# A change to a kernel

A Trainium2 kernel in raw Bass. Each change is traced through the code before it is run; then its result is given, and at the end why.

## The inputs

The reference program's inputs, by name, type and shape:

~~~text
L0_attn_x: float32 [4, 1024, 256]
L0_attn_q_w: float32 [256, 256]
L0_attn_k_w: float32 [256, 256]
L0_attn_v_w: float32 [256, 256]
L0_attn_q_b: float32 [256]
L0_attn_k_b: float32 [256]
L0_attn_v_b: float32 [256]
L0_attn_out_w: float32 [256, 256]
L0_attn_out_b: float32 [256]
L0_ffn_ln1_w: float32 [256]
L0_ffn_ln2_w: float32 [256]
L0_ffn_Wq: float32 [256, 256]
L0_ffn_Wk: float32 [256, 256]
L0_ffn_Wv: float32 [256, 256]
L0_ffn_Wo: float32 [256, 256]
L0_ffn_A: float32 [256, 16]
L0_ffn_B: float32 [16, 1024]
L0_ffn_W_in_base: float32 [1024, 256]
L0_ffn_W_up_base: float32 [1024, 256]
L0_ffn_W_down: float32 [256, 1024]
~~~

## The kernel

This version passes the check below. Parts that the changes do not touch are left out, as marked.

~~~python
from contextlib import ExitStack
import numpy as np
import concourse.bass as bass
from concourse import mybir
F32 = mybir.dt.float32
BF16 = mybir.dt.bfloat16
F32R = mybir.dt.float32r
ALU = mybir.AluOpType
ACT = mybir.ActivationFunctionType
AX = mybir.AxisListType
P = 128
B, S, D = 4, 1024, 256
H, HD = 16, 16
F = 1024
R = 16
KC = D // P
FC = F // P
CH = 512
CT = CH // P
HALVES = S // CH
GH = 4
GROUPS = B * H // GH
GD = GH * HD
NG = H // GH
ST = S // P
VW = 32
PARTS = 3
Q_PARTS = [0, 0, 1, 1, 0, 2]
K_PARTS = [0, 1, 0, 1, 2, 0]
SROWS = HD * len(Q_PARTS)
AROWS = SROWS + 2
SETS = 3
# ... lines 33 to 37 left out
AHEAD = 2
LN_EPS, RMS_EPS = 1e-5, 1e-6
MOD_SCALE = 0.1
MASKED = -1e30
class Program:
    def __init__(self, nc, ctx, a, out):
        self.nc, self.ctx, self.a, self.out = nc, ctx, a, out
    def sb(self, name, shape, dt=F32, ctx=None):
        return (ctx or self.ctx).enter_context(self.nc.sbuf_tensor(name, shape, dt))
    def ps(self, name, shape, ctx, dt=F32):
        return ctx.enter_context(self.nc.psum_tensor(name, shape, dt))
    def sem(self, name):
        return self.ctx.enter_context(self.nc.semaphore(name))
def build(nc, a, out):
    with ExitStack() as ctx:
        p = Program(nc, ctx, a, out)
        p.q_scr = [nc.dram_tensor(f"q_scr{n}", (PARTS, B * D, S), BF16, kind="Internal").ap() for n in range(2)]
        p.k_scr = [nc.dram_tensor(f"k_scr{n}", (PARTS, B * D, S), BF16, kind="Internal").ap() for n in range(2)]
        p.v_scr = [nc.dram_tensor(f"v_scr{n}", (GROUPS, S, GH * VW), F32, kind="Internal").ap() for n in range(2)]
        p.att_scr = [nc.dram_tensor(f"att_scr{n}", (GROUPS, S, GD), F32, kind="Internal").ap() for n in range(2)]
        p.u_scr = nc.dram_tensor("u_scr", (B * S, D), F32, kind="Internal").ap()
        p.zT_scr = nc.dram_tensor("zT_scr", (D, B * S), F32, kind="Internal").ap()
        p.ident = p.sb("ident", [P, P])
        p.ident_bf = p.sb("ident_bf", [P, P], BF16)
# ... lines 62 to 72 stand in the diff
                attention(p, 1, causal=True, behind=weights)
            feed_forward(p, weights)
def constants(p):
# ... lines 76 to 87 stand in the diff
            nc.gpsimd.memset(p.ident_bf[:], 0.0).then_inc(zeroed, 1)
            nc.gpsimd.memset(p.causal[:], 0.0).then_inc(zeroed, 1)
# ... lines 90 to 99 left out
def wait_apart(p, eng, sem, value):
    eng.wait_ge(sem, value)
# ... lines 102 to 107 stand in the diff
                     vout[:, :, hg * GH:(hg + 1) * GH, :].rearrange("p t h c -> p t (h c)")).then_inc(stored, 16)
def project_rope(p):
    nc, a = p.nc, p.a
    with ExitStack() as ctx:
        def sb(name, shape, dt=F32):
            return p.sb("r_" + name, shape, dt, ctx)
        def sem(name):
            return p.sem("r_" + name)
        NAMES = ("v", "q", "qr", "k", "kr")
        w = sb("w", [P, len(NAMES), KC, D])
        w_half = [sb(f"w_{n}", [P, len(NAMES), KC, D], F32R) for n in ("hi", "lo")]
# ... lines 119 to 126 left out
        xnT = [[sb(f"xnT_{n}{h}", [P, KC, CH], F32R) for n in ("hi", "lo")] for h in range(2)]
# ... lines 128 to 131 left out
        parts = [sb(f"parts{u}", [P, PARTS, CH], BF16) for u in range(2 * KC)]
        vout = [sb(f"v{h}", [P, CT, H, VW]) for h in range(2)]
        t_ps = p.ps("r_t_ps", [P, KC, CH], ctx)
        pair_ps = [p.ps(f"r_pair_ps{u}", [P, 2, CH], ctx) for u in range(2)]
        v_ps = p.ps("r_v_ps", [P, CT, D], ctx)
        w_in, hi_made, lo_made = sem("w_in"), sem("w_hi_made"), sem("w_lo_made")
        stats_done, mv_done, sd_done, rstd_done, xn_done = (sem(n) for n in ("stats_done", "mv_done", "sd_done", "rstd_done", "xn_done"))
        t_done, hi_done, lo_done, pair_done = sem("t_done"), sem("hi_done"), sem("lo_done"), sem("pair_done")
# ... lines 140 to 145 stand in the diff
        UB = UC * HALVES
        N_LOADS = 4
        HALF_PAIRS = ((0, 0), (0, 1), (1, 0))
        def chunk(b, h):
            return b * HALVES + h
        def unit(b, h, u):
            return b * UB + (h * UC + u)
# ... lines 153 to 158 left out
        with nc.Block() as block:
            @block.sync
            def _(sp):
                for u in range(UC):
# ... lines 163 to 178 stand in the diff
                    wait_apart(p, sp, vout_free[h], 16 * NG * (B + 1))
            @block.gpsimd
            def _(pool):
# ... lines 182 to 191 left out
                def step(this, turned, normed):
                    for u in range(UC):
                        add(*this, u)
                        if u:
                            last_part(*this, u - 1)
                    last_part(*this, UC - 1)
                for j in range(len(NAMES)):
                    pool.wait_ge(hi_made, j + 1)
# ... lines 200 to 205 stand in the diff
            @block.scalar
            def _(act):
                for j, n in enumerate(NAMES):
                    act.dma_start(w[:, j, :, :], rows_in(a["w_" + n])).then_inc(w_in, 16)
                for t, n in ((bias, "qk_bias"), (vbias, "v_bias"), (cos, "cos"), (sin, "sin")):
                    act.dma_start(t[:], a[n]).then_inc(w_in, 16)
                def root(b, h):
                    act.wait_ge(mv_done, CT * (chunk(b, h) + 1))
                    nc.scalar.activation(sd[h][:], mv[h][:, :, 1], ACT.Sqrt, bias=p.eps[:, 0:1]).then_inc(sd_done, 1)
                def round_turned(b, h):
                    act.wait_ge(t_done, chunk(b, h) + 1 + AHEAD)
# ... lines 217 to 226 left out
                def step(this, turned, normed):
                    if normed:
                        root(*normed)
                    for u in range(UC):
                        if u == 2 and turned:
                            round_turned(*turned)
                        first_part(*this, u)
                        if u:
                            second_part(*this, u - 1)
                    second_part(*this, UC - 1)
                root(0, 0)
                root(0, 1)
                act.wait_ge(w_in, 16 * (N_LOADS + len(NAMES)))
                for j in range(len(NAMES)):
                    nc.scalar.copy(w_half[0][:, j, :, :], w[:, j, :, :]).then_inc(hi_made, 1)
                round_turned(0, 0)
                steps(act, step)
            @block.vector
            def _(dve):
# ... lines 246 to 308 left out
                normalize(0, 1)
                rest_turned(0, 0)
                for load in range(2, len(p.x_in)):
                    dve.wait_ge(p.x_in[load], 16)
                dve.wait_ge(w_in, 16 * (N_LOADS + len(NAMES)))
                dve.wait_ge(v_ones, 2)
                steps(dve, step)
            @block.tensor
            def _(pe):
# ... lines 318 to 325 left out
                def step(this, turned, normed):
# ... lines 327 to 336 left out
                    for u in range(UC):
# ... lines 338 to 341 left out
                        for j in range(2):
                            name = 1 + 2 * (u // KC) + j
                            for kc in range(KC):
                                for i, (wh, xh) in enumerate(HALF_PAIRS):
                                    last = nc.tensor.matmul(pair_ps[u % 2][:, j, :], w_half[wh][:, name, kc, m * P:(m + 1) * P], xnT[h][xh][:, kc, :],
                                                            start=kc == 0 and i == 0, stop=kc == KC - 1 and i == 2)
                        last.then_inc(pair_done, 1)
                pe.sem_inc(t_done, AHEAD)
# ... lines 350 to 366 stand in the diff
        o_sb = sb("o", [P, S])
        rden = sb("rden", [P, ST * GH])
        o_out = sb("oout", [P, ST * GH, HD])
# ... lines 370 to 376 stand in the diff
        o_copied, rden_done, stored = sem("o_copied"), sem("rden_done"), sem("stored")
        LOADS = 2 * len(Q_PARTS) + 1
# ... lines 379 to 385 stand in the diff
        RG = SCORES + 2
# ... lines 387 to 392 left out
        for kt in range(ST):
# ... lines 394 to 418 left out
            return ring[number % 2]
# ... lines 420 to 433 stand in the diff
                        sp.dma_start(qa[s][SROWS + j:SROWS + j + 1, :, :].rearrange("o h (t q) -> o (h t) q", q=P),
                                     neg_max[:, j, :]).then_inc(neg_in, 16)
                def store(g, units_before):
                    wait_apart(p, sp, ring_free, units_before + 1 + AHEAD)
                    sp.dma_start(att_scr[bass.ds(g, 1), :, :].rearrange("o (t p) c -> p (o t) c", p=P),
                                 o_out[:].rearrange("p (t h) c -> p t (h c)", h=GH)).then_inc(stored, 16)
                def body(g, k, more, where):
# ... lines 441 to 452 stand in the diff
                        body(i * SETS + k, k, True, place)
                for g in range((GROUPS - SETS) // SETS * SETS, GROUPS - 1):
                    body(g, g % SETS, g + SETS < GROUPS, last_place if g == GROUPS - 2 else place)
                store(GROUPS - 1, END)
# ... lines 457 to 467 stand in the diff
                    if heads[0] == 0 and kt >= 2:
                        act.wait_ge(pv_done, ADDS * g + add_no[kt - 2, HALVES - 1] + 1)
# ... lines 470 to 542 left out
            def _(pe):
# ... lines 544 to 576 left out
                def keys_by_queries(g, s, n):
# ... lines 578 to 580 left out
                    for c, lo, hi in banks_of(kt):
# ... lines 582 to 589 stand in the diff
                        last.then_inc(s_full, 1)
# ... lines 591 to 604 left out
                def body(g, k, i, units):
# ... lines 606 to 624 left out
                    steps(g + 1, (k + 1) % SETS, 0, TURN, (g, k), between(False))
# ... lines 626 to 632 stand in the diff
                turn_max(0, SCORES, slot(SCORES), SCORES)
                pe.wait_ge(loaded[1], 16 * LOADS)
# ... lines 635 to 647 left out
def load_attention(sp, scr, b, h, att, loaded):
    for hg in range(NG):
        sp.dma_start(att[:, :, hg * GD:(hg + 1) * GD],
# ... lines 651 to 666 stand in the diff
        u = [sb(f"u{h}", [P, CT, D]) for h in range(2)]
        z = [sb(f"z{h}", [P, CT, D]) for h in range(2)]
        zT = [sb(f"zT{h}", [P, KC, CH]) for h in range(2)]
        stats = [[sb(f"stats{j}{h}", [P, CT, 6]) for h in range(2)] for j in range(2)]
        mv = [[sb(f"mv{j}{h}", [P, CT, 2]) for h in range(2)] for j in range(2)]
        scaled, square = [sb(f"scaled{h}", [P, CT]) for h in range(2)], [sb(f"square{h}", [P, CT]) for h in range(2)]
# ... lines 673 to 675 left out
        parts = [sb(f"parts{k}", [P, PARTS, CH], BF16) for k in range(2 * KC)]
        vout = [sb(f"v{h}", [P, CT, H, VW]) for h in range(2)]
        attT_ps = p.ps("f_attT_ps", [P, KC, CH], ctx)
# ... lines 679 to 686 stand in the diff
# ... lines 687 to 690 left out
        part_done = [sem(f"part{n}_done") for n in range(PARTS)]
        v_done, v_copied = sem("v_done"), sem("v_copied")
        parts_free = [sem(f"parts_free{k}") for k in range(2 * KC)]
        vout_free = [sem(f"vout_free{h}") for h in range(2)]
        u_free = [sem(f"u_free{h}") for h in range(2)]
# ... lines 696 to 702 stand in the diff
            return b * UB + (h * UC + i)
        def steps(eng, step):
# ... lines 705 to 709 left out
        with nc.Block() as block:
            @block.sync
            def _(sp):
                def load(b, h):
                    wait_apart(p, sp, att_turned, chunk(b, h) + 1)
                    load_attention(sp, p.att_scr[0], b, h, att[h], att_in[h])
                def step(b, h, ahead):
                    n = chunk(b, h)
                    if ahead:
                        load(*ahead)
                    wait_apart(p, sp, u_done, CT * (n + 1))
                    sp.dma_start(p.u_scr[bass.ds(n * CH, CH), :].rearrange("(t p) c -> p t c", p=P), u[h][:]).then_inc(u_free[h], 16)
                    wait_apart(p, sp, zT_done, n + 2)
                    sp.dma_start(p.zT_scr[:, bass.ds(n * CH, CH)].rearrange("(k p) t -> p k t", p=P), zT[h][:]).then_inc(zT_free[h], 16)
                    wait_apart(p, sp, v_copied, n + 2)
                    store_v(sp, p.v_scr[1], b, h, vout[h], vout_free[h])
                    for i in range(UC):
                        m = i % KC
                        scr = (p.q_scr if i < KC else p.k_scr)[1]
                        wait_apart(p, sp, part_done[2], unit(b, h, i) + 1 + AHEAD)
                        sp.dma_start(scr[:, bass.ds(b * D + m * P, P), h * CH:(h + 1) * CH].rearrange("a r t -> r a t"),
                                     parts[i][:]).then_inc(parts_free[i], 16)
                for i in range(UC):
                    sp.sem_inc(parts_free[i], 16)
                for h in range(2):
# ... lines 735 to 750 stand in the diff
                    wait_apart(p, sp, vout_free[h], 16 * NG * (B + 1))
                    wait_apart(p, sp, u_free[h], 16 * (B + 1))
                    wait_apart(p, sp, zT_free[h], 16 * (B + 1))
            @block.gpsimd
            def _(pool):
# ... lines 756 to 764 left out
                def step(b, h, norms, front):
                    if norms:
                        residual(*norms)
                    last_parts(b, h, range(UC))
                for h in range(2):
                    nc.gpsimd.memset(vout[h][:], 1.0).then_inc(v_ones, 1)
                pool.sem_inc(part_done[2], AHEAD)
                residual(0, 0)
# ... lines 773 to 782 stand in the diff
# ... lines 783 to 830 left out
            def _(dve):
# ... lines 832 to 892 left out
                dve.sem_inc(v_copied, 1)
# ... lines 894 to 910 stand in the diff
                def turn(ps, src, done):
                    for kc in range(KC):
# ... lines 913 to 930 left out
                def step(b, h, norms, front):
# ... lines 932 to 941 left out
                    for i in range(UC):
# ... lines 943 to 947 left out
                        last.then_inc(unit_done, 1)
                    if front:
# ... lines 950 to 960 stand in the diff
        def sb(name, shape, dt=F32, ctx=lasting):
            return p.sb("g_" + name, shape, dt, ctx)
        self.p = p
        shapes = {"gate": [P, KC, F], "up": [P, KC, F], "down": [P, FC, D], "a": [P, KC, P]}
        self.hi = {n: sb(f"hi_{n}", shape, F32R) for n, shape in shapes.items()}
        self.lo = {n: sb(f"lo_{n}", shape, F32R) for n, shape in shapes.items()}
# ... lines 967 to 980 stand in the diff
            instruction.then_inc(self.stepped, 1)
            pool.wait_ge(self.stepped, self.steps)
# ... lines 983 to 995 left out
        for kc in range(KC):
            step(nc.gpsimd.tensor_scalar(whole[:, kc * P:(kc + 1) * P], self.a[:, kc, :, :].rearrange("p r c -> p (r c)"), self.ln2[:, kc:kc + 1], None, ALU.mult))
        self.split(step, "a", whole[:, 0:KC * P])
        rep, rest, part = whole[:, 0:F], whole[:, F:2 * F], self.b_part
# ... lines 1000 to 1005 left out
        step(nc.gpsimd.tensor_tensor(part[2][:], rest, part[1][:], ALU.subtract))
        for j in range(PARTS):
# ... lines 1008 to 1013 stand in the diff
        step(self.p.nc.gpsimd.tensor_tensor(lo, whole, hi.bitcast(F32), ALU.subtract))
    def products(self, name):
        hi, lo = self.hi[name], self.lo[name]
        return ((hi, 0), (hi, 1), (lo, 0))
def feed_forward(p, w):
    nc = p.nc
    with ExitStack() as ctx:
        def sb(name, shape, dt=F32):
# ... lines 1022 to 1041 stand in the diff
        gate_ps = [p.ps(f"g_gate_ps{j}", [P, CH], ctx) for j in range(2)]
# ... lines 1043 to 1049 stand in the diff
        gate_done, up_done, silu_done, product_done, hi_done, hidden_done = (
            sem(n) for n in ("gate_done", "up_done", "silu_done", "product_done", "hi_done", "hidden_done"))
# ... lines 1052 to 1058 stand in the diff
            return b * HALVES + h
        def chunks(eng, step):
# ... lines 1061 to 1064 left out
            step((B - 1, 1), None)
# ... lines 1066 to 1087 stand in the diff
                for h in range(2):
                    wait_apart(p, sp, result_free[h], 16 * (B + 1))
            @block.gpsimd
# ... lines 1091 to 1104 stand in the diff
                        pool.wait_ge(mn_done, tile + 1 + CT)
                        nc.gpsimd.tensor_tensor(result[h][:, t, :], tile_of(p.x_all, tile), m[:, t, :], ALU.add).then_inc(result_done, 1)
# ... lines 1107 to 1110 left out
            @block.scalar
# ... lines 1112 to 1136 stand in the diff
                            z_hi(*following)
                        gate(*this, f)
                        if f:
                            round_hidden(*this, f - 1)
                        if f == FC - 2 and following:
                            turned(*following)
                    round_hidden(*this, FC - 1)
                    if following:
                        modulate(*following)
# ... lines 1146 to 1152 stand in the diff
                chunks(act, step)
            @block.vector
            def _(dve):
                def modulate(b, h):
# ... lines 1157 to 1167 stand in the diff
                    dve.wait_ge(modh_second, 3 * n + 3)
                    nc.vector.tensor_tensor(parts[Q3, :], modh_rest[Q3, :], modh_mid[Q3, :], ALU.subtract).then_inc(modh_packed, 1)
                def step(this, following):
                    b, h = this
                    c = chunk(b, h)
                    for f in range(FC):
                        n = c * FC + f
# ... lines 1175 to 1184 stand in the diff
                        nc.vector.tensor_tensor(m[:, tiles, :], down_ps[:, tiles, :], u[h][:, tiles, :], ALU.add).then_inc(m_done, 1)
# ... lines 1186 to 1202 left out
            def _(pe):
# ... lines 1204 to 1223 left out
                def step(this, following):
                    b, h = this
                    c = chunk(b, h)
                    for f in range(FC):
# ... lines 1228 to 1231 left out
                        for kc in range(KC):
# ... lines 1233 to 1239 stand in the diff
                    if following:
# ... lines 1241 to 1265 left out
    rows = np.arange(P) % half
# ... lines 1267 to 1273 left out
    for rep, part in enumerate(B_PARTS):
# ... lines 1275 to 1310 left out
~~~

## The check

Each version is built for the chip and then run in the instruction-level simulator with its race detector on. The run must end, and the outputs must be finite and agree with the reference within bounds. A version can fail by a data race, a semaphore race, a deadlock, NaN or inf, wrong values, a read of memory that it has not written, or a refusal by the build. The simulator fills memory that was never written with NaN and refuses most reads of bytes that still belong to an earlier tile. The race detector takes semaphore waits and drains, with what follows from them, as order. Queue order serves between TensorE's matmuls and transposes, except in the row-tile case below; on another engine it does not order a compute instruction's write after an earlier compute instruction's read, whatever the distance. It also counts as data races, when nothing orders them, two engines on one PSUM bank and 32-partition quadrant, reads included; two matmuls from different row tiles of one tiling mode into one bank and quadrant; and two Pool instructions in which different Q7 cores both read or both write the same 16 partitions, the cores being counted from each operand's start partition. A wait on an engine's compute instruction covers its earlier compute instructions. Most reads of SBUF or PSUM bytes last written under another tensor's name are refused, padding included.

## Change 1, to the kernel above

~~~diff
--- before.py
+++ after.py
@@ -62,11 +62,17 @@
         p.causal = p.sb("causal", [P, 2, P], BF16)
         p.eps = p.sb("eps", [P, 2])
         p.x_all = p.sb("x_all", [P, B * ST, D])
+        p.qa = [p.sb(f"q{s}", [P, GH, S], BF16) for s in range(SETS)]
+        p.ka = [p.sb(f"k{s}", [P, GH, S], BF16) for s in range(SETS)]
+        p.va = [p.sb(f"v{s}", [P, ST, GH, VW]) for s in range(SETS)]
+        p.loaded = [[p.sem(f"loaded{n}_{s}") for s in range(SETS)] for n in range(2)]
         p.waits_apart = p.sem("waits_apart")
         constants(p)
         project_rope(p)
-        attention(p, 0, causal=False)
-        project_ffn(p)
+        with ExitStack() as lasting:
+            inputs = ProjectionInputs(p, lasting)
+            attention(p, 0, causal=False, behind=inputs)
+            project_ffn(p, inputs)
         with ExitStack() as lasting:
             with ExitStack() as passing:
                 weights = FfnWeights(p, lasting, passing)
@@ -76,12 +82,16 @@
     nc = p.nc
     x_rows = [(h * CH, (h + 1) * CH) for h in range(HALVES)] + [(b * S, (b + 1) * S) for b in range(1, B)]
     p.x_in = [p.sem(f"x_in{n}") for n in range(len(x_rows))]
+    def load_x(sp, n):
+        lo, hi = x_rows[n]
+        sp.dma_start(p.x_all[:, lo // P:hi // P, :], p.a["x"][lo:hi, :].rearrange("(t p) c -> p t c", p=P)).then_inc(p.x_in[n], 16)
+    p.load_x = load_x
     zeroed, shaped = p.sem("const_zeroed"), p.sem("constants_shaped")
     with nc.Block() as block:
         @block.sync
         def _(sp):
-            for n, (lo, hi) in enumerate(x_rows):
-                sp.dma_start(p.x_all[:, lo // P:hi // P, :], p.a["x"][lo:hi, :].rearrange("(t p) c -> p t c", p=P)).then_inc(p.x_in[n], 16)
+            for n in range(HALVES):
+                load_x(sp, n)
         @block.gpsimd
         def _(pool):
             nc.gpsimd.memset(p.ident[:], 0.0).then_inc(zeroed, 1)
@@ -102,6 +112,13 @@
     eng.sem_inc(p.waits_apart, 1)
 def rows_in(w):
     return w.rearrange("(k p) n -> p k n", p=P)
+def load_group(p, sp, layer, g, s):
+    rows = bass.ds(g * GD, GD)
+    for j in range(len(Q_PARTS)):
+        for t, scr, part in ((p.qa[s], p.q_scr[layer], Q_PARTS[j]), (p.ka[s], p.k_scr[layer], K_PARTS[j])):
+            sp.dma_start(t[j * HD:(j + 1) * HD, :, :], scr[part, rows, :].rearrange("(h d) t -> d h t", d=HD)).then_inc(p.loaded[layer][s], 16)
+    sp.dma_start(p.va[s][:].rearrange("p t h c -> p t (h c)"),
+                 p.v_scr[layer][bass.ds(g, 1), :, :].rearrange("o (t p) c -> p (o t) c", p=P)).then_inc(p.loaded[layer][s], 16)
 def store_v(sp, scr, b, h, vout, stored):
     for hg in range(NG):
         sp.dma_start(scr[bass.ds(b * NG + hg, 1), h * CH:(h + 1) * CH, :].rearrange("o (t p) c -> p (o t) c", p=P),
@@ -140,6 +157,7 @@
         cos_done, sin_done, sum_done, rest_done = sem("cos_done"), sem("sin_done"), sem("sum_done"), sem("rest_done")
         part_done = [sem(f"part{n}_done") for n in range(PARTS)]
         v_done, v_copied, v_ones = sem("v_done"), sem("v_copied"), sem("v_ones")
+        ones_set = sem("ones_set")
         parts_free = [sem(f"parts_free{u}") for u in range(2 * KC)]
         vout_free = [sem(f"vout_free{h}") for h in range(2)]
         UC = 2 * KC
@@ -163,16 +181,28 @@
                     sp.sem_inc(parts_free[u], 16)
                 for h in range(HALVES):
                     sp.sem_inc(vout_free[h], 16 * NG)
-                with sp.Fori(0, B) as b:
+                sp.wait_ge(w_in, 16 * len(NAMES))
+                for n in range(HALVES, len(p.x_in)):
+                    p.load_x(sp, n)
+                def store(b, h):
+                    wait_apart(p, sp, v_copied, chunk(b, h) + 2)
+                    store_v(sp, p.v_scr[0], b, h, vout[h], vout_free[h])
+                    for u in range(UC):
+                        m = u % KC
+                        scr = (p.q_scr if u < KC else p.k_scr)[0]
+                        wait_apart(p, sp, part_done[2], unit(b, h, u) + 1 + AHEAD)
+                        sp.dma_start(scr[:, bass.ds(b * D + m * P, P), h * CH:(h + 1) * CH].rearrange("a r t -> r a t"),
+                                     parts[u][:]).then_inc(parts_free[u], 16)
+                with sp.Fori(0, B - 1) as b:
                     for h in range(HALVES):
-                        wait_apart(p, sp, v_copied, chunk(b, h) + 2)
-                        store_v(sp, p.v_scr[0], b, h, vout[h], vout_free[h])
-                        for u in range(UC):
-                            m = u % KC
-                            scr = (p.q_scr if u < KC else p.k_scr)[0]
-                            wait_apart(p, sp, part_done[2], unit(b, h, u) + 1 + AHEAD)
-                            sp.dma_start(scr[:, bass.ds(b * D + m * P, P), h * CH:(h + 1) * CH].rearrange("a r t -> r a t"),
-                                         parts[u][:]).then_inc(parts_free[u], 16)
+                        store(b, h)
+                for u in range(UC):
+                    sp.wait_ge(parts_free[u], 16 * (HALVES + 1))
+                for h in range(HALVES):
+                    sp.wait_ge(vout_free[h], 16 * NG * 2)
+                for h in range(HALVES):
+                    load_group(p, sp, 0, h, h)
+                    store(B - 1, h)
                 for u in range(UC):
                     wait_apart(p, sp, parts_free[u], 16 * (B * HALVES + 1))
                 for h in range(HALVES):
@@ -200,6 +230,9 @@
                     nc.gpsimd.tensor_tensor(w_half[1][:, j, :, :], w[:, j, :, :], w_half[0][:, j, :, :].bitcast(F32), ALU.subtract).then_inc(lo_made, 1)
                 for h in range(2):
                     nc.gpsimd.memset(vout[h][:], 1.0).then_inc(v_ones, 1)
+                for s in range(SETS):
+                    nc.gpsimd.memset(p.ka[s][SROWS:AROWS, :, :], 1.0).then_inc(ones_set, 1)
+                    pool.wait_ge(ones_set, s + 1)
                 pool.sem_inc(sum_done, AHEAD)
                 pool.sem_inc(part_done[2], AHEAD)
                 steps(pool, step)
@@ -350,17 +383,14 @@
                 turn(0, 0)
                 pe.wait_ge(lo_made, len(NAMES))
                 steps(pe, step)
-def attention(p, layer, causal, behind=None):
+def attention(p, layer, causal, behind):
     nc = p.nc
-    q_scr, k_scr, v_scr, att_scr = p.q_scr[layer], p.k_scr[layer], p.v_scr[layer], p.att_scr[layer]
+    qa, ka, va, loaded, att_scr = p.qa, p.ka, p.va, p.loaded[layer], p.att_scr[layer]
     with ExitStack() as ctx:
         def sb(name, shape, dt=F32):
             return p.sb(f"a{layer}_" + name, shape, dt, ctx)
         def sem(name):
             return p.sem(f"a{layer}_" + name)
-        qa = [sb(f"q{s}", [AROWS, GH, S], BF16) for s in range(SETS)]
-        ka = [sb(f"k{s}", [AROWS, GH, S], BF16) for s in range(SETS)]
-        va = [sb(f"v{s}", [P, ST, GH, VW]) for s in range(SETS)]
         probs = [sb(f"p{j}", [P, GH, S]) for j in range(2)]
         row_max = [sb(f"rmax{s}", [P, GH, ST]) for s in range(SETS)]
         neg_max = sb("negmax", [GH * ST, 2, P], BF16)
@@ -370,7 +400,6 @@
         ring = [p.ps(f"a{layer}_ring{j}", [P, S], ctx) for j in range(2)]
         s_ps = [p.ps(f"a{layer}_s{j}", [P, CH], ctx) for j in range(2)]
         o_ps = p.ps(f"a{layer}_o_ps", [P, S], ctx)
-        loaded, ones_set = [sem(f"loaded{s}") for s in range(SETS)], sem("ones_set")
         ring_full, ring_free = sem("ring_full"), sem("ring_free")
         neg_hi_done, neg_in = sem("neg_hi_done"), sem("neg_in")
         s_full, exp_done, pv_done = sem("s_full"), sem("exp_done"), sem("pv_done")
@@ -379,7 +408,7 @@
         STEPS = ST * GH
         TURN = 2 * GH
         SCORES = GH * ST
-        LEAD = 12 if causal else 6
+        LEAD = 16 if causal else 6
         SCORED_AT = STEPS - LEAD
         MAX_AT = SCORED_AT + (2 if causal else 0)
         OUT_AT = GH + 2
@@ -420,14 +449,6 @@
         with nc.Block() as block:
             @block.sync
             def _(sp):
-                def load(g, s):
-                    rows = bass.ds(g * GD, GD)
-                    for j in range(len(Q_PARTS)):
-                        for t, scr, part in ((qa[s], q_scr, Q_PARTS[j]), (ka[s], k_scr, K_PARTS[j])):
-                            sp.dma_start(t[j * HD:(j + 1) * HD, :, :],
-                                         scr[part, rows, :].rearrange("(h d) t -> d h t", d=HD)).then_inc(loaded[s], 16)
-                    sp.dma_start(va[s][:].rearrange("p t h c -> p t (h c)"),
-                                 v_scr[bass.ds(g, 1), :, :].rearrange("o (t p) c -> p (o t) c", p=P)).then_inc(loaded[s], 16)
                 def place_max(units_before, s):
                     wait_apart(p, sp, ring_free, units_before + 1 + AHEAD)
                     for j in range(2):
@@ -441,12 +462,12 @@
                     place_max(START + g * RG + where["max", 0], (k + 1) % SETS)
                     if more:
                         wait_apart(p, sp, pv_done, ADDS * (g + 1))
-                        load(g + SETS, k)
+                        load_group(p, sp, layer, g + SETS, k)
                     store(g, START + g * RG + where["out", 0])
                 sp.sem_inc(stored, 16)
                 sp.sem_inc(neg_in, 32)
-                for g in range(SETS):
-                    load(g, g)
+                for g in range(HALVES, SETS):
+                    load_group(p, sp, layer, g, g)
                 place_max(SCORES, 0)
                 with sp.Fori(0, (GROUPS - SETS) // SETS) as i:
                     for k in range(SETS):
@@ -457,11 +478,7 @@
                 sp.wait_ge(stored, 16 * (GROUPS + 1))
             @block.gpsimd
             def _(pool):
-                for s in range(SETS):
-                    nc.gpsimd.memset(ka[s][SROWS:AROWS, :, :], 1.0).then_inc(ones_set, 1)
-                    pool.wait_ge(ones_set, s + 1)
-                if behind:
-                    behind.prepare(pool)
+                behind.prepare(pool, stored)
             @block.scalar
             def _(act):
                 def exps(g, kt, before=None, heads=range(GH)):
@@ -582,8 +599,8 @@
                         m = exp_no[kt, h, c]
                         pe.wait_ge(exp_done, EXPS * g + m + 1)
                         diagonal = causal and lo == kt * P
-                        last = nc.tensor.matmul(s_ps[m % 2][:, lo - c * CH:hi - c * CH], ka[s][:, h, kt * P:(kt + 1) * P],
-                                                qa[s][:, h, lo:hi], start=True, stop=not diagonal)
+                        last = nc.tensor.matmul(s_ps[m % 2][:, lo - c * CH:hi - c * CH], ka[s][0:AROWS, h, kt * P:(kt + 1) * P],
+                                                qa[s][0:AROWS, h, lo:hi], start=True, stop=not diagonal)
                         if diagonal:
                             last = nc.tensor.matmul(s_ps[m % 2][:, lo - c * CH:lo - c * CH + P], p.ident_bf[:], p.causal[:, 1, :],
                                                     start=False, stop=True)
@@ -626,7 +643,6 @@
                 def first_between(n):
                     u = n + LEAD
                     score(1, u, SCORES + 1 + u, slot(SCORES + 1 + u))
-                pe.wait_ge(ones_set, SETS)
                 pe.wait_ge(loaded[0], 16 * LOADS)
                 for u in range(SCORES):
                     score(0, u, u, slot(u))
@@ -651,16 +667,41 @@
                      scr[bass.ds(b * NG + hg, 1), h * CH:(h + 1) * CH, :].rearrange("o (t p) c -> p (o t) c", p=P)).then_inc(loaded, 16)
 def tile_of(x, n):
     return x[:, bass.ds(n, 1), :].rearrange("p o c -> p (o c)")
-def project_ffn(p):
-    nc, a = p.nc, p.a
+class ProjectionInputs:
+    def __init__(self, p, lasting):
+        def sb(name, shape):
+            return p.sb("f_" + name, shape, F32, lasting)
+        self.p = p
+        self.w = {n: sb(f"w_{n}", [P, KC, D]) for n in ("out", "q2", "k2", "v2")}
+        self.ln1, self.obias = sb("ln1", [P, KC]), sb("obias", [P, D])
+        self.att = [sb(f"att{h}", [P, CT, D]) for h in range(2)]
+        self.att_in = [p.sem(f"f_att_in{h}") for h in range(2)]
+        self.loaded, self.scaled = p.sem("f_w_loaded"), p.sem("f_w_scaled")
+    def prepare(self, pool, stored):
+        nc, a = self.p.nc, self.p.a
+        for n, t in self.w.items():
+            pool.dma_start(t[:], rows_in(a["w_" + n])).then_inc(self.loaded, 16)
+        pool.dma_start(self.ln1[:], a["ln1"]).then_inc(self.loaded, 16)
+        pool.dma_start(self.obias[:], a["out_bias"]).then_inc(self.loaded, 16)
+        pool.wait_ge(self.loaded, 16 * 6)
+        done = 0
+        for name in ("q2", "k2", "v2"):
+            for kc in range(KC):
+                t = self.w[name][:, kc, :]
+                nc.gpsimd.tensor_scalar(t, t, self.ln1[:, kc:kc + 1], None, ALU.mult).then_inc(self.scaled, 1)
+                done += 1
+                pool.wait_ge(self.scaled, done)
+        pool.wait_ge(stored, 16 * (NG + 1))
+        for h in range(HALVES):
+            load_attention(pool, self.p.att_scr[0], 0, h, self.att[h], self.att_in[h])
+def project_ffn(p, inputs):
+    nc = p.nc
     with ExitStack() as ctx:
         def sb(name, shape, dt=F32):
             return p.sb("f_" + name, shape, dt, ctx)
         def sem(name):
             return p.sem("f_" + name)
-        w = {n: sb(f"w_{n}", [P, KC, D]) for n in ("out", "q2", "k2", "v2")}
-        ln1, obias = sb("ln1", [P, KC]), sb("obias", [P, D])
-        att = [sb(f"att{h}", [P, CT, D]) for h in range(2)]
+        w, obias, att, att_in = inputs.w, inputs.obias, inputs.att, inputs.att_in
         attT = [sb(f"attT{h}", [P, KC, CH]) for h in range(2)]
         y = [sb(f"y{h}", [P, CT, D]) for h in range(2)]
         yn = [sb(f"yn{h}", [P, CT, D]) for h in range(2)]
@@ -679,8 +720,7 @@
         zT_ps = p.ps("f_zT_ps", [P, KC, CH], ctx)
         row_ps = p.ps("f_row_ps", [P, CT, D], ctx)
         unit_ps = [p.ps(f"f_unit_ps{k}", [P, CH], ctx) for k in range(2)]
-        w_in, w_scaled, v_ones = sem("w_in"), sem("w_scaled"), sem("v_ones")
-        att_in = [sem(f"att_in{h}") for h in range(2)]
+        v_ones = sem("v_ones")
         att_turned, attT_done, z_turned, zT_done = sem("att_turned"), sem("attT_done"), sem("z_turned"), sem("zT_done")
         yps_done, y_done, yn_done, x1_done = sem("yps_done"), sem("y_done"), sem("yn_done"), sem("x1_done")
         stats_done, mv_done = [sem(f"stats_done{j}") for j in range(2)], [sem(f"mv_done{j}") for j in range(2)]
@@ -696,7 +736,6 @@
         zT_free = [sem(f"zT_free{h}") for h in range(2)]
         UC = 2 * KC
         UB = UC * HALVES
-        N_LOADS = 6
         def chunk(b, h):
             return b * HALVES + h
         def unit(b, h, i):
@@ -735,16 +774,19 @@
                     sp.sem_inc(u_free[h], 16)
                     sp.sem_inc(zT_free[h], 16)
                     sp.sem_inc(vout_free[h], 16 * NG)
-                for h in range(HALVES):
-                    load_attention(sp, p.att_scr[0], 0, h, att[h], att_in[h])
                 load(1, 0)
                 with sp.Fori(0, B - 2) as b:
                     step(b, 0, (b + 1, 1))
                     step(b, 1, (b + 2, 0))
                 step(B - 2, 0, (B - 1, 1))
                 step(B - 2, 1, None)
-                step(B - 1, 0, None)
-                step(B - 1, 1, None)
+                for i in range(UC):
+                    sp.wait_ge(parts_free[i], 16 * (HALVES + 1))
+                for h in range(HALVES):
+                    sp.wait_ge(vout_free[h], 16 * NG * 2)
+                for h in range(HALVES):
+                    load_group(p, sp, 1, h, h)
+                    step(B - 1, h, None)
                 for i in range(UC):
                     wait_apart(p, sp, parts_free[i], 16 * (B * HALVES + 1))
                 for h in range(2):
@@ -773,10 +815,6 @@
                 steps(pool, step)
             @block.scalar
             def _(act):
-                for n in ("out", "q2", "k2", "v2"):
-                    act.dma_start(w[n][:], rows_in(a["w_" + n])).then_inc(w_in, 16)
-                act.dma_start(ln1[:], a["ln1"]).then_inc(w_in, 16)
-                act.dma_start(obias[:], a["out_bias"]).then_inc(w_in, 16)
                 def root(b, h, j):
                     if j < 2:
                         act.wait_ge(mv_done[j], CT * (chunk(b, h) + 1))
@@ -894,17 +932,13 @@
                 dve.sem_inc(yn_done, CT * AHEAD)
                 dve.sem_inc(y_done, 1)
                 dve.sem_inc(rest_done, AHEAD)
-                dve.wait_ge(v_ones, 2)
-                dve.wait_ge(w_in, 16 * N_LOADS)
-                for name in ("q2", "k2", "v2"):
-                    for kc in range(KC):
-                        nc.vector.tensor_scalar(w[name][:, kc, :], w[name][:, kc, :], ln1[:, kc:kc + 1], None, ALU.mult).then_inc(w_scaled, 1)
                 for h in range(HALVES):
                     take_y(0, h)
                 norm_y(0, 0)
                 moments(0, 0, 1, lambda tile, t: tile_of(p.x_all, tile), x1_done)
                 norm_x1(0, 0)
                 invert(0, 0, 2)
+                dve.wait_ge(v_ones, 2)
                 steps(dve, step)
             @block.tensor
             def _(pe):
@@ -950,11 +984,9 @@
                         project_out(*front, n + 2)
                 pe.sem_inc(att_turned, AHEAD)
                 pe.sem_inc(z_turned, AHEAD)
-                pe.wait_ge(w_in, 16 * N_LOADS)
                 for h in range(HALVES):
                     turn_att(0, h)
                     project_out(0, h, 1)
-                pe.wait_ge(w_scaled, 3 * KC)
                 steps(pe, step)
 class FfnWeights:
     def __init__(self, p, lasting, passing):
@@ -967,14 +999,18 @@
         self.o = sb("w_o", [P, KC, D])
         self.a = sb("a_rep", [P, KC, REPS, R])
         self.b = sb("b_parts", [P, F], BF16)
+        self.att = [sb("att0", [P, CT, D])[:]]
+        self.zT = [sb("zT0", [P, KC, CH])[:]]
+        self.u = []
+        self.chunk_in, self.u_in = ([p.sem(f"g_{n}_in{h}") for h in range(2)] for n in ("chunk", "u"))
         self.ln2 = sb("ln2", [P, KC], F32, passing)
         self.a_in = sb("a_in", [P, KC, R], F32, passing)
         self.masks = sb("masks", [P, PARTS], F32, passing)
         self.whole = sb("whole", [P, KC * F], F32, passing)
-        self.b_part = [sb(f"b_part{j}", [P, F], BF16, passing) for j in range(PARTS)]
+        self.b_part = [sb(f"b_part{j}", [P, F], BF16, passing) for j in range(PARTS - 1)] + [self.b]
         self.loaded, self.stepped = p.sem("g_w_loaded"), p.sem("g_w_stepped")
         self.steps = 0
-    def prepare(self, pool):
+    def prepare(self, pool, stored):
         nc, a, whole = self.p.nc, self.p.a, self.whole
         def step(instruction):
             self.steps += 1
@@ -1008,6 +1044,15 @@
             step(nc.gpsimd.tensor_scalar(part[j][:], part[j][:], self.masks[:, j:j + 1], None, ALU.mult))
         step(nc.gpsimd.tensor_tensor(part[0][:], part[0][:], part[1][:], ALU.add))
         step(nc.gpsimd.tensor_tensor(self.b[:], part[0][:], part[2][:], ALU.add))
+        pool.wait_ge(stored, 16 * (NG + 1))
+        self.load_chunk(pool, 0, 0)
+    def load_chunk(self, eng, b, h):
+        p, n = self.p, b * HALVES + h
+        load_attention(eng, p.att_scr[1], b, h, self.att[h], self.chunk_in[h])
+        eng.dma_start(self.zT[h], p.zT_scr[:, bass.ds(n * CH, CH)].rearrange("(k p) t -> p k t", p=P)).then_inc(self.chunk_in[h], 16)
+    def load_residual(self, eng, b, h):
+        p, n = self.p, b * HALVES + h
+        eng.dma_start(self.u[h], p.u_scr[bass.ds(n * CH, CH), :].rearrange("(t p) c -> p t c", p=P)).then_inc(self.u_in[h], 16)
     def split(self, step, name, whole):
         hi, lo = (t[name][:].rearrange("p k n -> p (k n)") for t in (self.hi, self.lo))
         step(self.p.nc.gpsimd.tensor_copy(hi, whole))
@@ -1022,20 +1067,24 @@
             return p.sb("g_" + name, shape, dt, ctx)
         def sem(name):
             return p.sem("g_" + name)
-        woa = sb("woa", [P, KC, P])
-        att = [sb(f"att{h}", [P, CT, D]) for h in range(2)]
-        attT = sb("attT", [P, KC, CH])
-        whole_zT = [sb(f"zT{h}", [P, KC, CH]) for h in range(2)]
+        q_set, k_set = ([t[:].bitcast(F32) for t in sets] for sets in (p.qa, p.ka))
+        v_set = [t[:].rearrange("p t h c -> p (t h c)") for t in p.va]
+        def tokens(t):
+            return t.rearrange("p a (b c) -> p (a b) c", c=D)
+        silu, product = [q_set[0][:, j, :] for j in range(2)], [q_set[0][:, 2 + j, :] for j in range(2)]
+        mod, modh, modh_rest = (k_set[0][:, j, :] for j in range(3))
+        result = [tokens(q_set[1])[:, h * CT:(h + 1) * CT, :] for h in range(2)]
+        w.u = [tokens(k_set[1])[:, h * CT:(h + 1) * CT, :] for h in range(2)]
+        m = tokens(q_set[2])[:, 0:CT, :]
+        w.att.append(tokens(q_set[2])[:, CT:2 * CT, :])
+        attT = k_set[2][:, 0:KC, :]
+        w.zT.append(k_set[2][:, KC:2 * KC, :])
+        woa = v_set[0][:, 0:KC * P].rearrange("p (k n) -> p k n", k=KC)
+        modh_parts = [v_set[1 + h][:, 0:CH // 2].bitcast(BF16) for h in range(2)]
+        modh_mid = v_set[1][:, CH // 2:CH].bitcast(BF16)
+        att, whole_zT, u, chunk_in = w.att, w.zT, w.u, w.chunk_in
         zT = [[sb(f"zT_{n}{h}", [P, KC, CH], F32R) for n in ("hi", "lo")] for h in range(2)]
-        u = [sb(f"u{h}", [P, CT, D]) for h in range(2)]
-        mod, modh, modh_rest = sb("mod", [P, CH]), sb("modh", [P, CH]), sb("modh_rest", [P, CH])
-        modh_parts = [sb(f"modh_parts{h}", [P, CH], BF16) for h in range(2)]
-        modh_mid = sb("modh_mid", [P, CH], BF16)
-        silu = [sb(f"silu{j}", [P, CH]) for j in range(2)]
-        product = [sb(f"product{j}", [P, CH]) for j in range(2)]
         hidden = [sb(f"hidden_{n}", [P, FC, CH], F32R) for n in ("hi", "lo")]
-        m = sb("m", [P, CT, D])
-        result = [sb(f"result{h}", [P, CT, D]) for h in range(2)]
         stats, mv = sb("stats", [P, CT, 6]), sb("mv", [P, CT, 2])
         sd, rstd = sb("sd", [P, CT]), sb("rstd", [P, CT])
         t_ps = p.ps("g_t_ps", [P, KC, CH], ctx)
@@ -1043,7 +1092,6 @@
         up_ps = [p.ps(f"g_up_ps{j}", [P, CH], ctx) for j in range(2)]
         down_ps = p.ps("g_down_ps", [P, CT, D], ctx)
         woa_made, woa_done = sem("woa_made"), sem("woa_done")
-        chunk_in = [sem(f"chunk_in{h}") for h in range(2)]
         t_done, attT_done, low_done, mod_done, modh_done = (sem(n) for n in ("t_done", "attT_done", "low_done", "mod_done", "modh_done"))
         modh_first, modh_second, modh_packed = sem("modh_first"), sem("modh_second"), sem("modh_packed")
         z_hi_done, z_lo_done = sem("z_hi_done"), sem("z_lo_done")
@@ -1052,7 +1100,7 @@
         down_done, m_done, stats_done, mv_done, sd_done, rstd_done, mn_done, result_done = (
             sem(n) for n in ("down_done", "m_done", "stats_done", "mv_done", "sd_done", "rstd_done", "mn_done", "result_done"))
         result_free = [sem(f"result_free{h}") for h in range(2)]
-        C_LOADS = NG + 2
+        C_LOADS = NG + 1
         BANKS, BT = 2, CT // 2
         Z_AT = FC // 2
         def chunk(b, h):
@@ -1066,22 +1114,19 @@
         with nc.Block() as block:
             @block.sync
             def _(sp):
-                def load(b, h):
-                    n = chunk(b, h)
-                    load_attention(sp, p.att_scr[1], b, h, att[h], chunk_in[h])
-                    sp.dma_start(whole_zT[h][:], p.zT_scr[:, bass.ds(n * CH, CH)].rearrange("(k p) t -> p k t", p=P)).then_inc(chunk_in[h], 16)
-                    sp.dma_start(u[h][:], p.u_scr[bass.ds(n * CH, CH), :].rearrange("(t p) c -> p t c", p=P)).then_inc(chunk_in[h], 16)
                 def store(b, h):
                     wait_apart(p, sp, result_done, CT * (chunk(b, h) + 2))
-                    sp.dma_start(p.out[bass.ds(chunk(b, h) * CH, CH), :].rearrange("(t p) c -> p t c", p=P), result[h][:]).then_inc(result_free[h], 16)
+                    sp.dma_start(p.out[bass.ds(chunk(b, h) * CH, CH), :].rearrange("(t p) c -> p t c", p=P), result[h]).then_inc(result_free[h], 16)
                 for h in range(2):
                     sp.sem_inc(result_free[h], 16)
-                load(0, 0)
-                load(0, 1)
+                w.load_chunk(sp, 0, 1)
+                for h in range(HALVES):
+                    w.load_residual(sp, 0, h)
                 with sp.Fori(0, B - 1) as b:
                     for h in range(HALVES):
                         wait_apart(p, sp, m_done, BANKS * (chunk(b, h) + 1))
-                        load(b + 1, h)
+                        w.load_chunk(sp, b + 1, h)
+                        w.load_residual(sp, b + 1, h)
                         store(b, h)
                 store(B - 1, 0)
                 store(B - 1, 1)
@@ -1091,14 +1136,14 @@
             def _(pool):
                 def z_lo(b, h):
                     pool.wait_ge(z_hi_done, chunk(b, h) + 1)
-                    nc.gpsimd.tensor_tensor(zT[h][1][:], whole_zT[h][:], zT[h][0][:].bitcast(F32), ALU.subtract).then_inc(z_lo_done, 1)
+                    nc.gpsimd.tensor_tensor(zT[h][1][:], whole_zT[h], zT[h][0][:].bitcast(F32), ALU.subtract).then_inc(z_lo_done, 1)
                 def step(this, following):
                     b, h = this
                     for f in range(FC):
                         if f == Z_AT and following:
                             z_lo(*following)
                         pool.wait_ge(hi_done, chunk(b, h) * FC + f + 1)
-                        nc.gpsimd.tensor_tensor(hidden[1][:, f, :], product[f % 2][:], hidden[0][:, f, :].bitcast(F32), ALU.subtract).then_inc(hidden_done, 1)
+                        nc.gpsimd.tensor_tensor(hidden[1][:, f, :], product[f % 2], hidden[0][:, f, :].bitcast(F32), ALU.subtract).then_inc(hidden_done, 1)
                     pool.wait_ge(result_free[h], 16 * (b + 1))
                     for t in range(CT):
                         tile = chunk(b, h) * CT + t
@@ -1112,25 +1157,25 @@
             def _(act):
                 def z_hi(b, h):
                     act.wait_ge(chunk_in[h], 16 * C_LOADS * (b + 1))
-                    nc.scalar.copy(zT[h][0][:], whole_zT[h][:]).then_inc(z_hi_done, 1)
+                    nc.scalar.copy(zT[h][0][:], whole_zT[h]).then_inc(z_hi_done, 1)
                 def gate(b, h, f):
                     n = chunk(b, h) * FC + f
                     act.wait_ge(gate_done, n + 1)
                     act.wait_ge(product_done, n + 1)
-                    nc.scalar.activation(silu[f % 2][:], gate_ps[f % 2][:], ACT.Silu).then_inc(silu_done, 1)
+                    nc.scalar.activation(silu[f % 2], gate_ps[f % 2][:], ACT.Silu).then_inc(silu_done, 1)
                 def round_hidden(b, h, f):
                     n = chunk(b, h)
                     act.wait_ge(product_done, n * FC + f + 1 + AHEAD)
                     if f == 0:
                         act.wait_ge(down_done, BANKS * (n + 1))
-                    nc.scalar.copy(hidden[0][:, f, :], product[f % 2][:]).then_inc(hi_done, 1)
+                    nc.scalar.copy(hidden[0][:, f, :], product[f % 2]).then_inc(hi_done, 1)
                 def turned(b, h):
                     act.wait_ge(t_done, chunk(b, h) + 1)
-                    nc.scalar.copy(attT[:], t_ps[:]).then_inc(attT_done, 1)
+                    nc.scalar.copy(attT, t_ps[:]).then_inc(attT_done, 1)
                 def modulate(b, h):
                     act.wait_ge(low_done, chunk(b, h) + 1)
                     act.wait_ge(modh_done, chunk(b, h) + 1)
-                    nc.scalar.activation(mod[:], t_ps[:, 0, :], ACT.Tanh).then_inc(mod_done, 1)
+                    nc.scalar.activation(mod, t_ps[:, 0, :], ACT.Tanh).then_inc(mod_done, 1)
                 def step(this, following):
                     for f in range(FC):
                         if f == Z_AT and following:
@@ -1146,7 +1191,7 @@
                     act.wait_ge(mv_done, CT * (chunk(*this) + 1))
                     nc.scalar.activation(sd[:], mv[:, :, 1], ACT.Sqrt, bias=p.eps[:, 0:1]).then_inc(sd_done, 1)
                 act.wait_ge(woa_made, 1)
-                nc.scalar.copy(woa[:], t_ps[:, :, 0:P]).then_inc(woa_done, 1)
+                nc.scalar.copy(woa, t_ps[:, :, 0:P]).then_inc(woa_done, 1)
                 turned(0, 0)
                 z_hi(0, 0)
                 modulate(0, 0)
@@ -1157,11 +1202,11 @@
                     n = chunk(b, h)
                     parts = modh_parts[h]
                     dve.wait_ge(mod_done, n + 1)
-                    nc.vector.scalar_tensor_tensor(modh[:], mod[:], MOD_SCALE, t_ps[:, 1, :], ALU.mult, ALU.mult).then_inc(modh_done, 1)
+                    nc.vector.scalar_tensor_tensor(modh, mod, MOD_SCALE, t_ps[:, 1, :], ALU.mult, ALU.mult).then_inc(modh_done, 1)
                     dve.wait_ge(modh_done, n + 2)
-                    nc.vector.tensor_copy(parts[:], modh[:]).then_inc(modh_first, 1)
+                    nc.vector.tensor_copy(parts, modh).then_inc(modh_first, 1)
                     dve.wait_ge(modh_first, n + 1)
-                    nc.vector.tensor_tensor(modh_rest[:], modh[:], parts[:], ALU.subtract).then_inc(modh_second, 1)
+                    nc.vector.tensor_tensor(modh_rest, modh, parts, ALU.subtract).then_inc(modh_second, 1)
                     dve.wait_ge(modh_second, 3 * n + 1)
                     nc.vector.tensor_copy(modh_mid[Q3, :], modh_rest[Q3, :]).then_inc(modh_second, 1)
                     nc.vector.tensor_copy(parts[Q1, :], modh_rest[Q1, :]).then_inc(modh_second, 1)
@@ -1175,10 +1220,11 @@
                         dve.wait_ge(up_done, n + 1)
                         dve.wait_ge(silu_done, n + 1)
                         dve.wait_ge(hidden_done, n + 1)
-                        nc.vector.tensor_tensor(product[f % 2][:], silu[f % 2][:], up_ps[f % 2][:], ALU.mult).then_inc(product_done, 1)
+                        nc.vector.tensor_tensor(product[f % 2], silu[f % 2], up_ps[f % 2][:], ALU.mult).then_inc(product_done, 1)
                     if following:
                         modulate(*following)
                     dve.wait_ge(result_done, CT * (c + 1))
+                    dve.wait_ge(w.u_in[h], 16 * (b + 1))
                     for j in range(BANKS):
                         tiles = slice(j * BT, (j + 1) * BT)
                         dve.wait_ge(down_done, BANKS * (c + 1) + j + 1)
@@ -1233,7 +1279,7 @@
                             three(gate_ps[f % 2][:], "gate", cols, zT[h], kc == 0, False, kc)
                         if f == 0:
                             pe.wait_ge(modh_packed, c + 1)
-                        nc.tensor.matmul(gate_ps[f % 2][:], w.b[:, cols], modh_parts[h][:], start=False, stop=True).then_inc(gate_done, 1)
+                        nc.tensor.matmul(gate_ps[f % 2][:], w.b[:, cols], modh_parts[h], start=False, stop=True).then_inc(gate_done, 1)
                         for kc in range(KC):
                             last = three(up_ps[f % 2][:], "up", cols, zT[h], kc == 0, kc == KC - 1, kc)
                         last.then_inc(up_done, 1)
~~~

### Trace

1. The hunks, in order.
- build: `p.qa`, `p.ka`, `p.va` become whole-kernel tensors of P rows; `p.loaded[layer][s]` is new; `inputs` wraps attention 0 and `project_ffn`.
- constants: only x loads 0 and 1 are issued here; `load_x` is saved.
- `load_group` becomes a function.
- project_rope: semaphore `ones_set`; SP loads late x, and loads groups 0 and 1, each before the B-1 store of the same h; Pool gets three memsets of `p.ka[s][SROWS:AROWS]`.
- attention: local sets, loads and ones removed; LEAD 16 when causal; operands sliced `0:AROWS`; PE's `ones_set` wait removed; `behind.prepare(pool, stored)`.
- `ProjectionInputs`: weights, scaling and first attention chunks on Pool; project_ffn loses those and the `w_in` and `w_scaled` waits, and prefetches layer 1 groups 0 and 1.
- `FfnWeights`: `att0`, `zT0`, `chunk_in`, `u_in`; `b_part[2]` is `self.b`; chunk 0 is prefetched.
- feed_forward: buffers become views of the sets; C_LOADS is NG + 1; residual loads are separate.

2. Late x loads. SP waits `w_in` at 16*5 = 80, then issues x loads 2 to 4. Nine DMAs raise `w_in` to 144, all issued by Act, so 80 is reached without help from SP. DVE's `dve.wait_ge(p.x_in[load], 16)` for loads 2 on precedes `steps`. Any of the nine may supply the 80, but this wait only delays the loads and guards no bytes; whether the detector objects to such a wait rests on its own rules, and the same semaphore's full-count waits stay at 144.

3. Does `load_group(p, sp, 0, h, h)` read batch 0 rows that have landed? Groups 0 and 1 are rows 0-127 of the scratch, batch 0. `parts_free[u]` starts at 16, and b=0 adds 32, giving 48 = 16*(HALVES+1). Later stores on the same semaphore (up to 112 when SP waits) are the concern. Each is issued only after `wait_apart(p, sp, part_done[2], ...)`, for contents that overwrite `parts[u]`; the writers' free waits are in lines left out, which the preloaded 16 exists for. `vout_free[h]` reaches 64 + 64 = 128 = 16*NG*2 likewise. The same numbers serve project_ffn.

4. Loads for sets 0 and 1 write rows 0-95 of `ka`; the ones sit in rows 96-97, so neither overwrites the other. Attention then starts with `for g in range(HALVES, SETS)`, set 2 alone. Each set's first load adds 13*16 = 208 to `loaded[layer][s]`, which PE waits for as `16 * LOADS`. The loads in flight across the block end therefore remain covered.

5. New Pool memsets. Pool's order in project_rope is: five full-partition subtractions into `w_half[1]`, then
`nc.gpsimd.memset(vout[h][:], 1.0).then_inc(v_ones, 1)` for h = 0, 1, then
`nc.gpsimd.memset(p.ka[s][SROWS:AROWS, :, :], 1.0).then_inc(ones_set, 1)` with `pool.wait_ge(ones_set, s + 1)`.
SROWS = 16*6 = 96 and AROWS = 98. Are the neighbours ordered against the two-partition memset?

6. The check counts Q7 cores from each operand's start partition. The memset of `vout[1]` starts at partition 0, so partitions 96-111 belong to core 6. The memset of `p.ka[0][96:98]` starts at 96, so core 0 writes partitions 96-111. Different cores write the same 16 partitions, which counts as a race even though the bytes differ. The Trainium skill's GPSIMD Engine Reference states that consecutive Pool instructions are no barrier between cores: completion gates only whoever waits on the semaphore.

7. What could close it? `v_ones` is waited for by DVE (`dve.wait_ge(v_ones, 2)`), not by Pool before the memset. The last Pool wait above is `pool.wait_ge(hi_made, j + 1)` with j = 4, which comes from Act's copies and says nothing of the vout memsets. `pool.wait_ge(ones_set, 1)` follows the first ka memset, so it orders later instructions and not the one in front. In the old attention block these memsets were first on Pool in their block, with the block boundary in front and a wait behind; the move kept the waits behind and lost what stood in front. The race is therefore open on every schedule. The fifth `w_half[1]` subtraction also writes partitions 96-111 from core 6 with no wait before the ka memset, so the same finding applies to it.

8. The ones' later readers: PE's wait went, but project_rope's block ends before attention, and Pool has itself waited for `ones_set` at 3.

9. ProjectionInputs. Six loads, 96 on `loaded`; each scaling step is waited for. `pool.wait_ge(stored, 16 * (NG + 1))` = 80 is the initial 16 plus four stores, batch 0. PE and DVE lost `w_in` and `w_scaled` waits, but Pool's last `scaled` wait precedes the block end. `att_in[h]` still gets four loads per chunk.

10. Space in attention 1, in bytes. Base: 512 + 256 + 512 + 32 + 32768 = 34080; sets 3*(8192 + 8192 + 4096) = 61440; lasting: 51200 + 2048 + 1024 (REPS*R taken as P) + 2048 + 4096 + 4096 = 64512; passing: 32 + 128 + 32 + 8192 + 4096 = 12480; attention: 32768 + 384 + 512 + 4096 + 128 + 2048 = 39936. Total 212448, against about 212800 of the 224 KiB less 16 KiB. It fits by a few hundred bytes. The project_rope total cannot be formed.

11. `b_part[2]` as `self.b`: `step(nc.gpsimd.tensor_tensor(self.b[:], part[0][:], part[2][:], ALU.add))` writes exactly in place, and each step is waited for.

12. Feed-forward views: each bitcast set is [P, 4, 512] fp32 and each v set [P, 1024]. silu takes slots 0-1 and product 2-3 of q0; m and att[1] take tiles 0-3 and 4-7 of q2; attT and zT[1] take halves of k2; `modh_mid` (words 256-511 of v1) misses `modh_parts[0]` (0-255). No overlap. Views keep the sets' tensor names. `chunk_in` counts 5*16 per chunk and `u_in` 16; DVE waits `w.u_in[h]` before adding `u[h]`, and SP reloads it after `m_done`.

13. Weighing. Prefetch, views and space close on the printed lines as far as those go. The ka memset behind unawaited full-partition Pool writes in project_rope has no closing line and does not depend on timing, so it comes first. The forecast is a reported data race between Pool instructions on partitions 96-111.

Verdict before the run: it fails with a data race (chance of passing: 14 in 100).

### Result

The version failed with a semaphore race.

~~~text
SemaphoreRace: SP (I-98) waits for semaphore $114 r_w_in >= 80, which can be met by Activation (I-457) (incremented it to 16), Activation (I-458) (incremented it to 32), Activation (I-459) (incremented it to 48), Activation (I-460) (incremented it to 64), Activation (I-461) (incremented it to 80) and also by Activation (I-461) (incremented it to 80), Activation (I-462) (incremented it to 96), Activation (I-463) (incremented it to 112), Activation (I-464) (incremented it to 128), Activation (I-465) (incremented it to 144): on hardware the wait may pass after either.
~~~

## Trying a fix

SP's I-98 is the new `sp.wait_ge(w_in, 16 * len(NAMES))`. Activation issues nine loads on `r_w_in`, I-457 to I-465: five weights, then four constants, 144 in all. SP's threshold is 80, but the DMAs complete in any order, so I-461 to I-465 supply 80 as well as I-457 to I-461. Nothing orders the four constant loads after the wait or after the five weights. A repair needs a threshold that only one set of increments meets. The full count `16 * (N_LOADS + len(NAMES))`, which Act and DVE already use, does so without a new semaphore and still holds the late x loads back. No other printed wait shows this slip. Steps 5 to 7 found a separate gap: `pool.wait_ge(v_ones, 2)` before the first `ka` memset closes it.

~~~diff
--- before.py
+++ after.py
@@ -182,5 +182,5 @@
                 for h in range(HALVES):
                     sp.sem_inc(vout_free[h], 16 * NG)
-                sp.wait_ge(w_in, 16 * len(NAMES))
+                sp.wait_ge(w_in, 16 * (N_LOADS + len(NAMES)))
                 for n in range(HALVES, len(p.x_in)):
                     p.load_x(sp, n)
@@ -231,4 +231,5 @@
                 for h in range(2):
                     nc.gpsimd.memset(vout[h][:], 1.0).then_inc(v_ones, 1)
+                pool.wait_ge(v_ones, 2)
                 for s in range(SETS):
                     nc.gpsimd.memset(p.ka[s][SROWS:AROWS, :, :], 1.0).then_inc(ones_set, 1)
~~~

At 144 all nine increments are needed, so no other set can meet SP's wait. Act issues them without help from SP, so no cycle arises. `v_ones` reaches 2 only through Pool's own two memsets, and that wait covers the earlier subtractions too. Neither edit changes a count or space. The main risk is a fault hidden so far, such as LEAD 16 against left-out schedule lines or the early reads of scratch; that leaves the odds only moderately good. Chance of passing: 66 in 100.

The patched version stopped with an error in the simulator.

~~~text
RuntimeError: Attempt to update semaphore #143 f_att_in0 but it's being used by a software dma
~~~

### A second try, on top of the first

The first fault is gone; a fault it hid now shows. The message says that `f_att_in0` belongs to a software DMA when something else updates it. In `ProjectionInputs.prepare`, change 1 has Pool issue four loads on `att_in[0]`; in project_ffn SP's `load(1, 0)` then raises the same semaphore from its own queue. `att_in[1]` is shared likewise, and `chunk_in[0]` by `self.load_chunk(pool, 0, 0)` and SP's `w.load_chunk(sp, b + 1, h)`. Pool's DMAs need semaphores of their own, while later waits keep their totals of 64 or 80. Pool can take its own completions, on `loaded` (96 plus 128 is 224) and on a new `g_chunk_early` (80), then pass on 16 * NG or 16 * (NG + 1) by `sem_inc`. That keeps the prefetch and leaves every reader's wait alone.

~~~diff
--- before.py
+++ after.py
@@ -695,5 +695,8 @@
         pool.wait_ge(stored, 16 * (NG + 1))
         for h in range(HALVES):
-            load_attention(pool, self.p.att_scr[0], 0, h, self.att[h], self.att_in[h])
+            load_attention(pool, self.p.att_scr[0], 0, h, self.att[h], self.loaded)
+        pool.wait_ge(self.loaded, 16 * (6 + NG * HALVES))
+        for h in range(HALVES):
+            pool.sem_inc(self.att_in[h], 16 * NG)
 def project_ffn(p, inputs):
     nc = p.nc
@@ -1005,4 +1008,5 @@
         self.u = []
         self.chunk_in, self.u_in = ([p.sem(f"g_{n}_in{h}") for h in range(2)] for n in ("chunk", "u"))
+        self.chunk_early = p.sem("g_chunk_early")
         self.ln2 = sb("ln2", [P, KC], F32, passing)
         self.a_in = sb("a_in", [P, KC, R], F32, passing)
@@ -1047,9 +1051,12 @@
         step(nc.gpsimd.tensor_tensor(self.b[:], part[0][:], part[2][:], ALU.add))
         pool.wait_ge(stored, 16 * (NG + 1))
-        self.load_chunk(pool, 0, 0)
-    def load_chunk(self, eng, b, h):
+        self.load_chunk(pool, 0, 0, self.chunk_early)
+        pool.wait_ge(self.chunk_early, 16 * (NG + 1))
+        pool.sem_inc(self.chunk_in[0], 16 * (NG + 1))
+    def load_chunk(self, eng, b, h, arrived=None):
         p, n = self.p, b * HALVES + h
-        load_attention(eng, p.att_scr[1], b, h, self.att[h], self.chunk_in[h])
-        eng.dma_start(self.zT[h], p.zT_scr[:, bass.ds(n * CH, CH)].rearrange("(k p) t -> p k t", p=P)).then_inc(self.chunk_in[h], 16)
+        arrived = self.chunk_in[h] if arrived is None else arrived
+        load_attention(eng, p.att_scr[1], b, h, self.att[h], arrived)
+        eng.dma_start(self.zT[h], p.zT_scr[:, bass.ds(n * CH, CH)].rearrange("(k p) t -> p k t", p=P)).then_inc(arrived, 16)
     def load_residual(self, eng, b, h):
         p, n = self.p, b * HALVES + h
~~~

Every semaphore that Pool's DMAs raise is now separate from SP's. The earlier wait for 96 comes before the eight loads that bring `loaded` to 224, so neither wait has a rival. `sem_inc` follows the full wait, and readers inherit that order with unchanged totals. SBUF is unchanged and one semaphore is added. Remaining risk lies in later parts not yet run: the LEAD 16 schedule, the feed-forward views and waits on left-out lines. Chance of passing: 70 in 100.

The patched version passed the check.

The run confirms that the two edits together pass the check; the patched version was not run on a chip. The patch cures both reported faults. It makes the late x loads wait for the four table loads too, and Pool wait for its prefetched chunks within the attention blocks. The `v_ones` wait was never tested alone. The waits on `att_in` stand on left-out lines, so their total of 64 is inferred.

## Why change 1 failed

Two rules decide the case. The check lists a semaphore race: a wait for a count must not be one that different increments, unordered against it and against each other, can meet. The Trainium skill's DMA page says completion is not FIFO per issuing engine. Before the change Act and DVE waited only for the full 144, which needs every increment.

The second rule is read from the simulator's refusal: a semaphore in use by Pool's software DMAs may not be updated by another queue's DMAs. The message does not name the updating instruction; that it is SP's `load(1, 0)` or a later load of SP is inferred from the code. What a chip would do with the shared semaphore was not tried. Before the change SP alone issued the loads that raise `att_in` and `chunk_in`, so each had one kind of DMA.

The ambiguity is real on a chip, but SP's wait gates only the start of x loads 2 to 4, which read an input and fill their own rows of `p.x_all`; DVE waits for them separately. Early passage would change only timing, so at this wait only the checker objects.

The trace in hindsight. The forecast was wrong. Step 2 had the cause in hand: "Any of the nine may supply the 80". It then set it aside because the wait "guards no bytes" and left the rule to the detector. Nobody needs to read stale bytes for this failure: the check lists it without that condition, and 80 against a total of 144 on one semaphore was printed.

Step 9 recorded that "`att_in[h]` still gets four loads per chunk" but checked the count and not the issuer, which had become Pool for batch 0 and remained SP for the rest. Step 12 did the same with `chunk_in`. Step 13 was therefore false in saying that the prefetch closes on the printed lines.

Step 13 ranked only the Pool finding of steps 5 to 7. That finding stands on the printed lines: the `vout[1]` memset starts at partition 0, the `p.ka[0]` memset at 96, and no Pool wait lies between, so cores 6 and 0 write the same 16 partitions. No message reports it, and no run tested it alone. The patched version closes it with `pool.wait_ge(v_ones, 2)`, which also covers the earlier subtractions. What was false was calling it the first failure.

To carry over. When a change adds a wait for part of the count of a semaphore, as here with several DMAs in flight, check whether a different set of increments can reach that value. If so, and the increments not counted are ordered neither after the wait nor after the counted ones, this check reports a semaphore race, even where the wait guards no data. When a load moves to Pool, check also that no other engine's DMA raises its semaphore.
